# A change to a kernel

A Trainium2 kernel in raw Bass. Each change is traced through the code before it is run; then its result is given, and at the end why.

## The inputs

The reference program's inputs, by name, type and shape:

~~~text
x: float32 [256, 1024]
src: int32 [8192]
dst: int32 [8192]
L0_gnn_W_hh: float32 [2048, 1024]
L0_gnn_b_hh: float32 [1024]
L0_gnn_W_oo: float32 [2048, 1024]
L0_gnn_b_oo: float32 [1024]
L0_gnn_W_ho: float32 [2048, 1024]
L0_gnn_b_ho: float32 [1024]
L0_gnn_W_a: float32 [1024, 1]
L0_gnn_b_a: float32 [1]
L0_gnn_W_hn: float32 [2048, 1024]
L0_gnn_b_hn: float32 [1024]
L0_gnn_W_on: float32 [2048, 1024]
L0_gnn_b_on: float32 [1024]
L0_ffn_hasher_w: float32 [32, 1024]
L0_ffn_keys: float32 [256, 32]
L0_ffn_values_down: float32 [256, 1024, 32]
L0_ffn_values_up: float32 [256, 32, 1024]
L0_ffn_scale: float32 [1]
~~~

## The kernel

This version passes the check below. Parts that the changes do not touch are left out, as marked.

~~~python
from contextlib import ExitStack
import concourse.bass as bass
from concourse import mybir
from concourse.alu_op_type import AluOpType as ALU
F32 = mybir.dt.float32
F32R = mybir.dt.float32r
BF16 = mybir.dt.bfloat16
F16 = mybir.dt.float16
I32 = mybir.dt.int32
U32 = mybir.dt.uint32
ACT = mybir.ActivationFunctionType
RMAX = bass.bass_isa.ReduceOp.max
P = 128
N = 256
NT = N // P
D = 1024
C = D // P
HALF = 512
NH = 64
PADN = N + 2 * NH
PADZ = N + NH
E = 8192
ET = E // P
HEAD = 6
FIRST_TILE = [0, 1, HEAD]
JT = ET - HEAD
NBK = 16
WN = JT + NBK
COLS = HEAD + WN
CHUNK = 4
REGS = 8
ROW = 80
CHUNKS = (JT + CHUNK - 1) // CHUNK
STACK_BASE = (64, 0, 128, 192)
STACK_HI = (0, 64, 0, 64)
STACK_BLOCK = (1, 0, 2, 3)
PART = 16
XP = 256
PD = 32
TOPK = 4
GX = 16
NG = XP // GX
UNIT = 4096
WUNITS = 20
SLOT_W = WUNITS // 2
LAST = SLOT_W + NG
EPS = 1e-5
NEVER = -3.0e38
BLOCKS = GX * PD // P
def gnn_ffn(nc, x, src, dst, W_hh, b_hh, W_oo, b_oo, W_ho, b_ho, W_a, b_a, W_hn, b_hn, W_on, b_on,
            hasher_w, keys, values_down, values_up, scale, out):
    ctx = ExitStack()
    with ctx:
        def sb(name, shape, dt=F32, where=ctx):
            return where.enter_context(nc.sbuf_tensor(name, shape, dt))
        def sem(name):
            return ctx.enter_context(nc.semaphore(name))
# ... lines 58 to 69 left out
        iota = sb("iota", [P, N])
        iota16 = sb("iota16", [P, N], F16)
        node = sb("node", [P, 2])
        block_pos = sb("block_pos", [P, 4])
# ... lines 74 to 86 left out
        segmax = sb("segmax", [P, N])
        segall = sb("segall", [P, N])
# ... lines 89 to 93 left out
        idx_col = sb("idx_col", [P, 2, ET])
# ... lines 95 to 119 left out
            tab_src = sb("tab_src", [P, 4, D], F32R, edge)
# ... lines 121 to 151 left out
        with ExitStack() as late:
            pT = sb("pT", [P, NT, N], F32, late)
            rden = sb("rden", [P, N], F32, late)
            with ExitStack() as pairs:
                head_src = sb("head_src", [P, HEAD, N], F16, pairs)
                head_dst = sb("head_dst", [P, 2, 2, N], F16, pairs)
                oh_dst = sb("oh_dst", [P, 2, WN, NH], F16, pairs)
            junk2 = oh_dst[:, 0, 0:16, :].bitcast(BF16).rearrange("p (s k) n -> p s (k n)", s=4)
            zT_hi = sb("zT_hi", [P, C, PADZ], F32R, late)
            zT_lo = sb("zT_lo", [P, C, PADZ], F32R, late)
        hT_sb = sb("hT_sb", [PD, N])
        top = sb("top", [P, NT, 8])
        topi = sb("topi", [P, NT, 8], U32)
        topf = sb("topf", [P, NT, 8])
        tope = sb("tope", [P, NT, 8])
        tsum = sb("tsum", [P, NT, 2])
        route = sb("route", [P, NT, XP])
        act_g = sb("act_g", [P, NT, GX * PD])
        gw = sb("gw", [P, NT, GX * PD])
        gT_hi = sb("gT_hi", [P, BLOCKS, N], F32R)
        gT_lo = sb("gT_lo", [P, BLOCKS, N], F32R)
        ps = ctx.enter_context(nc.psum_tensor("ps", [P, 8 * HALF], F32))
        def bank(b, n=1):
            return ps[:, b * HALF:(b + n) * HALF]
        def pairs_hl(b):
            return bank(4 + b)[0:NH, :].rearrange("p (k a n) -> p k a n", k=4, a=2)
        turned_cn = [[bank(4 * k + 2 * t, 2).rearrange("p (c n) -> p c n", c=C) for t in range(NT)]
                     for k in range(2)]
        high_cn = bank(4, 4).rearrange("p (c n) -> p c n", c=C)
        x_loaded = [sem(f"x_loaded{t}") for t in range(NT)]
        idx_loaded = sem("idx_loaded")
        small_loaded = sem("small_loaded")
        edge_loaded = sem("edge_loaded")
        first_batch = sem("first_batch")
        batch_loaded = sem("batch_loaded")
        loaded = [sem(f"loaded{s}") for s in range(2)]
        loaded_late = [sem(f"loaded_late{s}") for s in range(2)]
        hi_ready = [sem(f"hi_ready{s}") for s in range(2)]
        lo_ready = [sem(f"lo_ready{s}") for s in range(2)]
        used = [sem(f"used{s}") for s in range(2)]
        consts = sem("consts")
        pool_chain = sem("pool_chain")
        chain = sem("chain")
        var_ready = sem("var_ready")
        root_ready = sem("root_ready")
        norm_ready = sem("norm_ready")
        nfhi_ready = sem("nfhi_ready")
        nflo_ready = sem("nflo_ready")
        turned = sem("turned")
        turned_hi = sem("turned_hi")
# ... lines 202 to 226 left out
        headsrc_ready = sem("headsrc_ready")
# ... lines 228 to 232 left out
        tabhi_ready = sem("tabhi_ready")
        tablo_ready = sem("tablo_ready")
        onehot_ready = sem("onehot_ready")
        gap_ready = sem("gap_ready")
        gathered = sem("gathered")
        pen_ready = sem("pen_ready")
        dot_done = sem("dot_done")
        seg_done = sem("seg_done")
        segall_ready = sem("segall_ready")
        peak_done = sem("peak_done")
# ... lines 243 to 275 left out
        def pair_of(i):
            return (2, 0, 1, 2, 0, 2)[i]
        def rows(w, half, quarter):
            v = w[half * D:(half + 1) * D, :].rearrange("(p c) n -> p c n", c=C)
            return v[:, 4 * quarter:4 * quarter + 4, :]
# ... lines 281 to 286 left out
        def half(t, s, j, down=False):
            if down:
                return t[:, s, :].rearrange("p (n k) -> p n k", n=GX)[:, :, j * 4 * PD:(j + 1) * 4 * PD]
            return t[:, s, j * UNIT // 2:(j + 1) * UNIT // 2]
        def tokens(t3, c, t):
            return t3[:, c, NH:NH + P] if t == 0 else t3[:, c, 4 * NH:PADN]
        def token_columns(k, t):
            if t == 1:
                return ((4 * NH, 0, P),)
            return ((NH, NH, NH), (2 * NH, 0, NH)) if k == 0 else ((2 * NH, 0, P),)
        block = ctx.enter_context(nc.Block())
        @block.sync
        def _(sp):
# ... lines 300 to 302 left out
            for u in range(WUNITS):
                s, n = u % 2, u // 2
                if u == 16:
                    sp.wait_ge(seg_done, COLS)
                    for t in range(NT):
                        sp.dma_start(xt[:, t, :], x_v[:, t, :]).then_inc(x_again, 16)
                    sp.dma_start(hash_w[:], hasher_w).then_inc(hash_loaded, 16)
                    sp.dma_start(keys_n[:], keys.rearrange("(t p) w -> p t w", p=P)).then_inc(hash_loaded, 16)
                for j, there in enumerate((loaded, loaded_late)):
                    if n:
                        sp.wait_ge(lo_ready[s], 2 * n - 1 + j)
                    two = raw[:, s, :].rearrange("p (c n) -> p c n", c=4)[:, 2 * j:2 * j + 2, :]
                    sp.dma_start(two, unit_source[u][:, 2 * j:2 * j + 2, :]).then_inc(there[s], 16)
                if u == 1:
# ... lines 317 to 321 left out
                    sp.dma_start(wa_b, W_a.rearrange("n a -> (n a)").partition_broadcast(P)).then_inc(edge_loaded, 16)
            sp.wait_ge(lo_ready[0], 2 * SLOT_W)
            sp.dma_start(raw_down, down_v[:, 0:GX, :]).then_inc(loaded[0], 16)
            with sp.Fori(0, NG - 1) as g:
                sp.wait_ge(lo_ready[0], 2 * g + 2 * (SLOT_W + 1))
                sp.dma_start(raw_down, down_v[:, bass.ds((g + 1) * GX, GX), :]).then_inc(loaded[0], 16)
                sp.wait_ge(lo_ready[1], 2 * g + 2 * SLOT_W)
                sp.dma_start(raw_up[1], up_v[:, bass.ds(g * BLOCKS, BLOCKS), :]).then_inc(loaded[1], 16)
            sp.wait_ge(lo_ready[0], 2 * LAST)
            sp.dma_start(raw_up[0], up_v[:, (NG - 1) * BLOCKS:NG * BLOCKS, :]).then_inc(loaded[0], 16)
            out_v = out.rearrange("(t p) n -> p t n", p=P)
# ... lines 333 to 338 left out
        def _(pool):
# ... lines 340 to 343 left out
            def constant(ins):
                made[0] += 1
                ins.then_inc(consts, 1)
                pool.wait_ge(consts, made[0])
            nc.gpsimd.memset(ident[:], 0.0).then_inc(pool_chain, 1)
            nc.gpsimd.memset(sel_ones[:], 1.0).then_inc(pool_chain, 1)
            pool.wait_ge(pool_chain, 2)
            constant(nc.gpsimd.affine_select(out=ident[:], in_=ident[:], compare_op=ALU.not_equal, fill=1.0,
                                             base=0, pattern=[[-1, P]], channel_multiplier=1))
# ... lines 353 to 374 left out
            constant(nc.gpsimd.tensor_copy(ident16[:], ident[:]))
            constant(nc.gpsimd.memset(ones16[:], 1.0))
            constant(nc.gpsimd.affine_select(out=below16[:], in_=ones16[:], compare_op=ALU.is_gt, fill=0.0,
                                             base=0, pattern=[[1, P]], channel_multiplier=-1))
            def head_destinations(i):
                if i >= 3:
                    pool.wait_ge(gathered, i - 1)
                for b in range(4):
                    last = nc.gpsimd.tensor_scalar(ohx[:, i % 2, 4 + b, :], idx_b[:, 1, i * P:(i + 1) * P],
                                                   block_pos[:, b:b + 1], None, ALU.is_equal)
                last.then_inc(headdst_pool, 1)
            pool.wait_ge(batch_loaded, 32)
            head_destinations(1)
            head_destinations(2)
            pool.wait_ge(sorted_ready, 1)
            for n in range(CHUNKS):
                if n >= 2:
                    pool.wait_ge(permuted, n - 1)
                if 1 <= n <= HEAD - 3:
                    head_destinations(n + 2)
                for j in range(CHUNK * n, min(CHUNK * n + CHUNK, JT)):
                    last = nc.gpsimd.tensor_scalar(chunk_row[:, n % 2, j % CHUNK, :], iota16[:, 0:P], keep[:, 3, j:j + 1],
                                                   None, ALU.is_equal)
                last.then_inc(row_ready, 1)
            pool.wait_ge(decoded, 1)
            pool.wait_ge(gathered, HEAD)
            for w in range(WN):
                nc.gpsimd.tensor_scalar(same[:, w % 2, :], iota16[:, 1:NH + 1], slot_idx[:, 1, w:w + 1], None,
                                        ALU.is_equal).then_inc(win_same, 1)
                nc.gpsimd.tensor_scalar(oh_src[:, w, :], iota16[:, 1:NH + 1], slot_idx[:, 0, w:w + 1], None,
                                        ALU.is_equal).then_inc(win_src, 1)
                pool.wait_ge(win_same, w + 1)
                nc.gpsimd.tensor_scalar(pen[:, w, :], same[:, w % 2, :], 1.0, -NEVER,
                                        ALU.subtract, ALU.mult).then_inc(win_pen, 1)
            def pool_lo(s, n, parts=(0, 1), down=False):
                for j in parts:
                    pool.wait_ge(hi_ready[s], 2 * n + j + 1)
                    nc.gpsimd.tensor_tensor(half(wlo, s, j, down), half(raw, s, j, down),
                                            half(whi, s, j, down).bitcast(F32), ALU.subtract)\
                        .then_inc(lo_ready[s], 1)
            pool.wait_ge(seg_done, COLS)
            nc.gpsimd.partition_all_reduce(segall[:], segmax[:], P, RMAX).then_inc(segall_ready, 1)
            for i in range(HEAD):
                nc.gpsimd.tensor_scalar(head_src[:, i, :], iota16[:], idx_col[:, 0, i:i + 1], None,
                                        ALU.is_equal).then_inc(headsrc_ready, 1)
            nc.gpsimd.memset(ones[:], 1.0).then_inc(pool_chain, 1)
            pool.wait_ge(paired, 1)
            nc.gpsimd.memset(zT_hi[:, :, NH:2 * NH].bitcast(F32), 0.0).then_inc(z_zeroed, 1)
            nc.gpsimd.memset(zT_lo[:, :, NH:2 * NH].bitcast(F32), 0.0).then_inc(z_zeroed, 1)
            pool_lo(0, SLOT_W, down=True)
            pool_lo(0, SLOT_W + 1, parts=(0,), down=True)
        @block.scalar
        def _(act):
            for a, ends in enumerate((src, dst)):
                act.dma_start(idx_b[:, a, 0:P], ends[0:P].partition_broadcast(P)).then_inc(first_batch, 16)
            act.dma_start(idx_rows[:, 0, :], src.rearrange("(t p) -> t p", p=P)).then_inc(idx_loaded, 16)
            act.dma_start(idx_rows[:, 1, :], dst.rearrange("(t p) -> t p", p=P)).then_inc(idx_loaded, 16)
            def root(k, first, last):
                act.wait_ge(var_ready, k)
                nc.scalar.activation(ln[:, 1, first:last], ln[:, 0, first:last], ACT.Sqrt).then_inc(root_ready, 1)
            def turn_hi(k):
                for t in range(NT):
                    act.wait_ge(turned, NT * k + t + 1)
                    for to, at, w in token_columns(k, t):
                        last = nc.scalar.activation(nT_hi[:, :, to:to + w], turned_cn[k][t][:, :, at:at + w], ACT.Copy)
                    last.then_inc(turned_hi, 1)
            def hi(s, n, first=False, down=False, other=False, parts=(0, 1)):
                for j in parts:
                    act.wait_ge(loaded_late[s] if j and n < SLOT_W else loaded[s], 16 * n + 16)
                    if not first:
                        act.wait_ge(used[s], 2 * n + (0 if other else j - 1))
                    nc.scalar.activation(half(whi, s, j, down), half(raw, s, j, down), ACT.Copy)\
                        .then_inc(hi_ready[s], 1)
# ... lines 448 to 463 left out
            def table_hi(k, h):
                for t in range(NT):
                    if t == 0:
                        act.wait_ge(table_done, 2 * (k - 1) + h + 1)
                    else:
                        act.wait_ge(used[1], 4 * k + 2 * h + 2)
                    act.wait_ge(gathered, FIRST_TILE[k])
                    if k == 1 and h == 1:
                        act.wait_ge(sorted_ready, 1)
# ... lines 473 to 476 left out
            def rank_rows():
                act.wait_ge(ranked, 1)
                for k in range(2):
                    last = nc.scalar.activation(place[:, 8 * k:8 * k + 8, :].rearrange("p k j -> p (k j)"),
                                                bank(6 + k)[:, 0:8 * JT], ACT.Copy)
                nc.scalar.activation(total[:], bank(7)[:, HALF - NBK:HALF], ACT.Copy).then_inc(rank_out, 1)
# ... lines 483 to 492 left out
            for i in range(WN // 2):
# ... lines 494 to 496 left out
                else:
                    act.wait_ge(seg_done, HEAD)
                nc.scalar.activation(gap, bank(i % 2), ACT.Abs, bias=rel_neg[:, 0:1]).then_inc(gap_ready, 1)
                act.wait_ge(gap_ready, i + 1)
                if i >= 2:
                    act.wait_ge(gathered, HEAD + 2 * i - 2)
                nc.scalar.activation(ring[:, i % 2, :, :].rearrange("p n e -> p (n e)"), gap, ACT.Relu,
                                     bias=1.0, scale=-1.0).then_inc(onehot_ready, 1)
# ... lines 505 to 537 left out
            def silu(g):
                act.wait_ge(used[0], 2 * g + 2 * (SLOT_W + 1))
                nc.scalar.activation(act_g[:].rearrange("p t n -> p (t n)"), d_cols, ACT.Silu)\
                    .then_inc(silu_ready, 1)
            def gT_hi_part(g, to=gT_hi):
                act.wait_ge(gT_done, g + 1)
                nc.scalar.activation(to[:].rearrange("p b n -> p (b n)"), t_cols, ACT.Copy)\
                    .then_inc(gThi_ready, 1)
# ... lines 546 to 559 left out
        def _(dve):
            links = [0]
            def link(ins):
                links[0] += 1
                ins.then_inc(chain, 1)
                dve.wait_ge(chain, links[0])
            def lo(s, n, down=False, parts=(0, 1)):
                for j in parts:
                    dve.wait_ge(hi_ready[s], 2 * n + (j + 1))
                    nc.vector.tensor_tensor(half(wlo, s, j, down), half(raw, s, j, down),
                                            half(whi, s, j, down).bitcast(F32), ALU.subtract)\
                        .then_inc(lo_ready[s], 1)
            def layer_norm(k, tiles, meanwhile=None):
                for t in tiles:
                    if k == 1:
# ... lines 575 to 595 left out
                for t in tiles:
                    nc.vector.tensor_scalar(nf[:, t, :], xt[:, t, :], mv[:, t, 0:1], ln[:, 4, t:t + 1],
                                            ALU.subtract, ALU.mult).then_inc(norm_ready, 1)
            def turn_lo(k):
                for t in range(NT):
                    dve.wait_ge(turned_hi, NT * k + t + 1)
                    for to, at, w in token_columns(k, t):
                        last = nc.vector.tensor_tensor(nT_lo[:, :, to:to + w], turned_cn[k][t][:, :, at:at + w],
                                                       nT_hi[:, :, to:to + w].bitcast(F32), ALU.subtract)
                    last.then_inc(turned_lo, 1)
            def pick():
                dve.wait_ge(consts, 6)
                dve.wait_ge(first_batch, 32)
                for a in range(2):
                    for j, number in enumerate((row_no[:, 0:1], node[:, 1:2])):
                        last = nc.vector.tensor_scalar(head_pick[:, j * N + a * P:j * N + (a + 1) * P], idx_b[:, a, 0:P],
                                                       number, None, ALU.is_equal)
                last.then_inc(picker_ready, 1)
# ... lines 614 to 628 left out
            def head_onehot(i):
                dve.wait_ge(batch_loaded, 32)
                if i >= 3:
                    dve.wait_ge(gathered, i - 1)
                for b in range(4):
                    last = nc.vector.tensor_scalar(ohx[:, i % 2, b, :], idx_b[:, 0, i * P:(i + 1) * P],
                                                   block_pos[:, b:b + 1], None, ALU.is_equal)
                last.then_inc(head_ready, 1)
# ... lines 637 to 650 left out
            def bucket_counts():
                dve.wait_ge(counted, 1)
                link(nc.vector.tensor_copy(count16[:], bank(7)[0:JT, HALF - 2 * NBK:HALF - NBK]))
                nc.vector.tensor_tensor(earlier[:], count16[:].unsqueeze(2).to_broadcast([JT, NBK, JT]),
                                        below16[0:JT, 0:JT].unsqueeze(1).to_broadcast([JT, NBK, JT]), ALU.mult)\
                    .then_inc(counts_ready, 1)
# ... lines 657 to 677 left out
            def window_rows():
# ... lines 679 to 693 left out
                nc.vector.scalar_tensor_tensor(out=win_row[:, 3, 0:WN], in0=kind, scalar=float(N),
                                               in1=win_row[:, 2, 0:WN], op0=ALU.mult, op1=ALU.add).then_inc(pair_column, 1)
                dve.wait_ge(pair_column, 1)
                nc.vector.tensor_scalar(win_row[:, 3, 0:WN], win_row[:, 3, 0:WN], 2.0, None, ALU.mult).then_inc(windows_ready, 1)
            def chunk_columns(n):
                dve.wait_ge(sorted_ready, 1)
# ... lines 700 to 706 left out
                nc.vector.tensor_tensor(equal, iota16[:, 0:WN].unsqueeze(1).to_broadcast([P, count, WN]),
                                        keep[:, 2, some].unsqueeze(2).to_broadcast([P, count, WN]),
                                        ALU.is_equal).then_inc(equal_ready, 1)
                dve.wait_ge(equal_ready, n + 1)
                for a in range(2):
# ... lines 712 to 714 left out
            def decode():
                dve.wait_ge(permuted, CHUNKS)
                values = bank(6)[:, 0:2 * WN].rearrange("p (a w) -> p a w", a=2)
                nc.vector.tensor_copy(slot_idx16[:], values)
                nc.vector.tensor_copy(slot_idx[:], values).then_inc(decoded, 1)
# ... lines 720 to 726 left out
            dve.wait_ge(smallT, 1)
            nc.vector.tensor_copy(idx_col[:].rearrange("p a t -> p (a t)"), bank(6)[:, 0:2 * ET]).then_inc(small_ready, 1)
            lo(0, 2)
            def table_lo(k, h):
                tab = (tab_src, tab_dst)[h]
                for q in range(4):
                    at, b = STACK_HI[q], STACK_BLOCK[q]
                    dve.wait_ge(tabhi_ready, 8 * (k - 1) + 4 * h + q + 1)
                    nc.vector.tensor_tensor(tab[NH - at:P - at, b, :], bank(4 * h + 2 * (q // 2), 2)[at:at + NH, :],
                                            tab[at:at + NH, b, :].bitcast(F32), ALU.subtract).then_inc(tablo_ready, 1)
            def dot(i, q):
                dve.wait_ge(gathered, i + 1)
                nc.vector.scalar_tensor_tensor(out=bank(q, 2), in0=bank(q, 2), scalar=0.0, in1=wa_b[:],
                                               op0=ALU.max, op1=ALU.mult,
                                               accum_out=logit[:, i:i + 1]).then_inc(dot_done, 1)
            def edge_tile(i, q):
                dot(i, 2 * q)
                if i:
                    dve.wait_ge(seg_done, i)
                nc.vector.tensor_scalar(pen_head[:], iota[:], idx_col[:, 1, i:i + 1], NEVER,
                                        ALU.not_equal, ALU.mult).then_inc(pen_ready, 1)
                dve.wait_ge(pen_ready, i + 1)
                dve.wait_ge(dot_done, i + 1)
                nc.vector.scalar_tensor_tensor(out=segmax[:], in0=pen_head[:], scalar=logit[:, i:i + 1],
                                               in1=segmax[:], op0=ALU.add, op1=ALU.max).then_inc(seg_done, 1)
            dve.wait_ge(edge_loaded, 32)
            dve.wait_ge(small_ready, 1)
# ... lines 754 to 767 left out
            for i in range(1, HEAD):
# ... lines 769 to 771 left out
                chunk_columns(i + 1)
            lo(1, 4)
            for n in range(HEAD + 1, HEAD + 5):
                chunk_columns(n)
            lo(0, 5)
            for n in range(HEAD + 5, CHUNKS):
                chunk_columns(n)
            decode()
            table_lo(2, 0)
            lo(1, 5)
            window_rows()
            lo(0, 6)
            table_lo(2, 1)
            def block_columns(g):
                some = slice(g * REGS, min((g + 1) * REGS, WN))
                return nc.values_load_multi_w_load_instructions(
                    win_row[0:1, 2, some], engines=[dve.engine], min_val=0, max_val=3 * NH,
                    skip_runtime_bounds_check_because="three comparisons with 0 or 1 as result, times 64")[1]
            def window_peak(w, at):
                dve.wait_ge(win_pen, w + 1)
                dve.wait_ge(dot_done, HEAD + w + 1)
                dve.wait_ge(seg_done, HEAD + w)
                some = segmax[:, bass.ds(at, NH)]
                nc.vector.scalar_tensor_tensor(out=some, in0=pen[:, w, :], scalar=logit[:, HEAD + w:HEAD + w + 1],
                                               in1=some, op0=ALU.add, op1=ALU.max).then_inc(seg_done, 1)
            dve.wait_ge(windows_ready, 1)
            for w in range(WN):
                dot(HEAD + w, 2 + 2 * (w % 3))
                if w == 24:
                    lo(1, 6)
                if w:
                    window_peak(w - 1, at)
                if w % REGS == 0:
                    columns = block_columns(w // REGS)
                at = columns[w % REGS]
            window_peak(WN - 1, at)
            dve.wait_ge(seg_done, COLS)
            link(nc.vector.tensor_scalar(logit[:], logit[:], ba_b[:, 0:1], None, ALU.add))
            dve.wait_ge(segall_ready, 1)
            for i in range(HEAD):
                if i >= 4:
                    dve.wait_ge(peak_done, i - 3)
                nc.vector.scalar_tensor_tensor(out=junk2[:, i % 4, :], in0=iota[:], scalar=idx_col[:, 1, i:i + 1],
                                               in1=segall[:], op0=ALU.is_equal, op1=ALU.mult,
                                               accum_out=peak[:, i:i + 1]).then_inc(peak_done, 1)
            for w in range(WN):
                if w % REGS == 0:
                    columns = block_columns(w // REGS)
                if w in (24, 56):
                    lo(w // 56, 7)
                dve.wait_ge(peak_done, HEAD + w - 3)
                nc.vector.scalar_tensor_tensor(out=junk2[:, (HEAD + w) % 4, 0:NH], in0=iota[:, 1:NH + 1],
                                               scalar=slot_idx[:, 1, w:w + 1],
                                               in1=segall[:, bass.ds(columns[w % REGS], NH)], op0=ALU.is_equal,
                                               op1=ALU.mult, accum_out=peak[:, HEAD + w:HEAD + w + 1]).then_inc(peak_done, 1)
            dve.wait_ge(peak_done, COLS)
            link(nc.vector.tensor_scalar(peak[:], peak[:], ba_b[:, 0:1], None, ALU.add))
            nc.vector.tensor_tensor(peak[:], logit[:], peak[:], ALU.subtract).then_inc(diff_ready, 1)
            dve.wait_ge(ex_ready, 2)
            link(nc.vector.tensor_copy(ex_hi[:], ex_16[:]))
            nc.vector.tensor_tensor(ex_lo[:], ex[:], ex_hi[:], ALU.subtract).then_inc(ex_split, 1)
            dve.wait_ge(ex_split, 1)
            for i in range(HEAD):
                if i >= 2:
                    dve.wait_ge(head_paired, i - 1)
                for part, e in enumerate((ex_hi, ex_lo)):
                    last = nc.vector.tensor_scalar(head_dst[:, i % 2, part, :], iota16[:], idx_col[:, 1, i:i + 1],
                                                   e[:, i:i + 1], ALU.is_equal, ALU.mult)
                last.then_inc(headdst_ready, 1)
                if i == 1:
                    for n in range((WN + PART - 1) // PART):
                        some = slice(n * PART, min((n + 1) * PART, WN))
                        cols = slice(HEAD + some.start, HEAD + some.stop)
                        for part, e in enumerate((ex_hi, ex_lo)):
                            last = nc.vector.scalar_tensor_tensor(
                                out=oh_dst[:, part, some, :], in0=pen[:, some, :], scalar=0.0,
                                in1=e[:, cols].unsqueeze(2).to_broadcast([P, some.stop - some.start, NH]),
                                op0=ALU.is_equal, op1=ALU.mult)
                        last.then_inc(oh_ready, 1)
            for b in range(4):
                dve.wait_ge(pT_hi, b + 1)
                o = pT[(b % 2) * NH:(b % 2) * NH + NH, b // 2, :].rearrange("p (k n) -> p k n", k=4)
                nc.vector.tensor_tensor(o, pairs_hl(b)[:, :, 1, :], o, ALU.add).then_inc(pT_ready, 1)
            dve.wait_ge(den_ready, 1)
            link(nc.vector.tensor_scalar(rden[:], bank(6)[:, 0:N], 1e-30, None, ALU.max))
            link(nc.vector.reciprocal(rden[:], rden[:]))
            for t in range(NT):
                last = nc.vector.tensor_tensor(pT[:, t, :], pT[:, t, :], rden[:], ALU.mult)
            last.then_inc(pTn_ready, 1)
            dve.wait_ge(hash_turned, 1)
            nc.vector.tensor_copy(hashT[:].rearrange("p c w -> p (c w)"), bank(7)[:, 0:C * PD])
            nc.vector.tensor_copy(keysT[:], bank(7)[0:PD, XP:2 * XP]).then_inc(hash_ready, 1)
            lo(0, 8)
            dve.wait_ge(zhi_ready, 1)
            nc.vector.tensor_tensor(zT_lo[:, :, 0:NH], high_cn[:, :, 0:NH], zT_hi[:, :, 0:NH].bitcast(F32),
                                    ALU.subtract)
            nc.vector.tensor_tensor(zT_lo[:, :, 2 * NH:PADZ], high_cn[:, :, NH:N],
                                    zT_hi[:, :, 2 * NH:PADZ].bitcast(F32), ALU.subtract).then_inc(zlo_ready, 1)
            lo(1, 8)
            lo(0, 9)
            lo(1, 9)
            dve.wait_ge(x_again, 16 * NT)
            for t in range(NT):
# ... lines 875 to 907 left out
            def weigh(g):
                dve.wait_ge(silu_ready, g + 1)
                for t in range(NT):
                    w = route[:, t, bass.ds(g * GX, GX)].unsqueeze(2).to_broadcast([P, GX, PD])
                    last = nc.vector.tensor_tensor(gw[:, t, :].rearrange("p (n w) -> p n w", n=GX),
                                                   act_g[:, t, :].rearrange("p (n w) -> p n w", n=GX), w, ALU.mult)
                last.then_inc(gw_ready, 1)
            def gT_lo_part(g, to=gT_lo, part_hi=gT_hi):
                dve.wait_ge(gThi_ready, g + 1)
                nc.vector.tensor_tensor(to[:].rearrange("p b n -> p (b n)"), bank(6, 2),
                                        part_hi[:].rearrange("p b n -> p (b n)").bitcast(F32), ALU.subtract)\
                    .then_inc(gTlo_ready, 1)
            weigh(0)
            dve.wait_ge(lo_ready[0], 2 * (SLOT_W + 1) + 1)
            lo(0, SLOT_W + 1, down=True, parts=(1,))
            for t in range(NT):
# ... lines 924 to 934 left out
            for n in range(2 * NT):
                t, cols = n // 2, slice((n % 2) * HALF, (n % 2 + 1) * HALF)
                dve.wait_ge(summed, n + 1)
                nc.vector.scalar_tensor_tensor(out=xt[:, t, cols], in0=bank(n), scalar=scale_b[:, 0:1],
                                               in1=xt[:, t, cols], op0=ALU.mult, op1=ALU.add).then_inc(out_ready, 1)
        @block.tensor
        def _(pe):
            def transpose(o, i):
                k = i.shape[0]
                return nc.tensor.transpose(o, i, ident[0:k, 0:k])
            def turn(k):
                for t in range(NT):
                    pe.wait_ge(norm_ready, k * NT + t + 1)
                    for c in range(C):
                        last = transpose(turned_cn[k][t][:, c, :],
                                         nf[:, t, :].rearrange("p (q c) -> p c q", c=C)[:, c, :])
                    last.then_inc(turned, 1)
# ... lines 952 to 966 left out
            def three(o, a_hi, a_lo, b_hi, b_lo, start, stop):
                nc.tensor.matmul(o, a_hi, b_hi, start=start, stop=False)
                nc.tensor.matmul(o, a_lo, b_hi, start=False, stop=False)
                return nc.tensor.matmul(o, a_hi, b_lo, start=False, stop=stop)
            def add_bias(o, rows, g, start=True, stop=False):
                cols = slice(g * HALF, (g + 1) * HALF)
                nc.tensor.matmul(o, rows, bias_hi[:, cols], start=start, stop=False)
                return nc.tensor.matmul(o, rows, bias_lo[:, cols], start=False, stop=stop)
            w_hi = [whi[:, s, :].rearrange("p (c n) -> p c n", c=4) for s in range(2)]
            w_lo = [wlo[:, s, :].rearrange("p (c n) -> p c n", c=4) for s in range(2)]
            def window_values(k, g, most):
                some = slice(g * REGS, min((g + 1) * REGS, WN))
                return nc.values_load_multi_w_load_instructions(
                    win_row[0:1, k, some], engines=[pe.engine], min_val=0, max_val=most,
                    skip_runtime_bounds_check_because="a count of 0 to 3 of comparisons, times a constant")[1]
            def gather(q, hot, a, b):
                for h in range(2):
                    nc.tensor.matmul(bank(q + h), hot[:, 0, :], src_rows[:, bass.ds(a + h * HALF, HALF)],
                                     start=True, stop=False)
                    last = nc.tensor.matmul(bank(q + h), hot[:, 1, :], dst_rows[:, bass.ds(b + h * HALF, HALF)],
                                            start=False, stop=True)
                last.then_inc(gathered, 1)
            def gather_head(i):
                q, oh = 2 * pair_of(i), ohx[:, i % 2, :, :]
                for side, tab in enumerate((tab_src, tab_dst)):
                    for n, b in enumerate(STACK_BLOCK):
                        if i == 1:
                            pe.wait_ge(tablo_ready, 4 * side + n + 1)
                        for h in range(2):
                            last = nc.tensor.matmul(bank(q + h), oh[:, 4 * side + b, :],
                                                    tab[:, b, h * HALF:(h + 1) * HALF],
                                                    start=side == 0 and n == 0, stop=side == 1 and n == 3)
                last.then_inc(gathered, 1)
            def count_buckets():
                pe.wait_ge(bucket_ready, 1)
                for k in range(NBK):
                    last = nc.tensor.matmul(bank(7)[0:JT, HALF - 2 * NBK + k:HALF - 2 * NBK + k + 1],
                                            in_bucket[:, k, :], ones16[:, 0:1], start=True, stop=True)
                last.then_inc(counted, 1)
            def rank_edges():
                pe.wait_ge(counts_ready, 1)
                nc.tensor.matmul(bank(7)[:, HALF - NBK:HALF], ones16[0:JT, :], count16[:], start=True, stop=True)
                for k in range(2):
                    some = slice(8 * k, 8 * k + 8)
                    o = bank(6 + k)[:, 0:8 * JT]
                    nc.tensor.matmul(o, below16[:], in_bucket[:, some, :].rearrange("p k j -> p (k j)"),
                                     start=True, stop=False)
                    last = nc.tensor.matmul(o, ones16[0:JT, :], earlier[:, some, :].rearrange("p k j -> p (k j)"),
                                            start=False, stop=True)
                last.then_inc(ranked, 1)
            def permute(n):
                pe.wait_ge(row_ready, n + 1)
                pe.wait_ge(col_ready, n + 1)
                for j in range(CHUNK * n, min(CHUNK * n + CHUNK, JT)):
                    last = nc.tensor.matmul(bank(6)[:, 0:2 * WN], chunk_row[:, n % 2, j % CHUNK, :],
                                            chunk_col[:, n % 2, j % CHUNK, :], start=j == 0, stop=j == JT - 1)
                last.then_inc(permuted, 1)
            def spread(i):
                if i >= 2:
                    pe.wait_ge(gap_ready, i - 1)
                for n in range(4):
                    w, a = 2 * i + n // 2, n % 2
                    last = nc.tensor.matmul(bank(i % 2)[:, n * P:(n + 1) * P],
                                            slot_idx16[:, a, w:w + 1].to_broadcast([P, P]), ident16[:],
                                            start=True, stop=True)
                last.then_inc(bcast_done, 1)
            def between(k, h, c):
                if k == 1 and h == 0 and c == 3:
                    count_buckets()
                if k == 1 and h == 0 and c == 6:
                    rank_edges()
                if k == 2 and h == 0:
                    permute(HEAD - 1 + c)
                if k == 2 and h == 1 and c == C // 2 - 1:
                    pe.wait_ge(tablo_ready, 12)
                    pe.wait_ge(decoded, 1)
                    spread(0)
                    spread(1)
            def project(k, h):
# ... lines 1046 to 1049 left out
                def add(c, t):
                    s, cc = c // 4, c % 4
                    for g in range(2):
                        last = three(bank(4 * h + 2 * t + g), tokens(nT_hi, c, t), tokens(nT_lo, c, t),
                                     w_hi[s][:, cc, g * HALF:(g + 1) * HALF],
                                     w_lo[s][:, cc, g * HALF:(g + 1) * HALF],
                                     start=h == 0 and c == 0, stop=c == C - 1)
                    return last
                def ready(c):
                    if c % 2 == 0:
                        pe.wait_ge(lo_ready[c // 4], 2 * (2 * k + h) + (c % 4) // 2 + 1)
                together = C if h == 0 else C // 2
                for c in range(together):
# ... lines 1063 to 1080 left out
            for h in range(2):
                for s in range(2):
                    if h == 0:
                        pe.wait_ge(featlo_ready, s + 1)
                    for cc in range(4):
                        if cc % 2 == 0:
                            pe.wait_ge(lo_ready[s], 2 * h + cc // 2 + 1)
                        c = 4 * s + cc
                        for g in range(2):
# ... lines 1090 to 1101 left out
            for g in range(2):
                last = add_bias(bank(4 + g), sel[:, 0, :], g, start=False, stop=True)
            last.then_inc(gathered, 1)
            pe.wait_ge(turned_lo, NT)
            pe.wait_ge(small_ready, 1)
# ... lines 1107 to 1139 left out
            def node_bias(t):
                first = (3 * P + NH, 4 * P)[t]
                for g in range(2):
                    add_bias(bank(2 * t + g), sel_cols[:, first:first + P], g)
            pe.wait_ge(gap_ready, WN // 2)
            node_bias(0)
            def new_nodes(aT_hi, aT_lo, columns, u, first_kind, stop=False, parts=(0, 1)):
                s = u % 2
                tiles = tuple(enumerate(columns[:1] if first_kind else columns[1:]))
                def add(t, at, j):
                    for c in (4 * s + 2 * j, 4 * s + 2 * j + 1):
                        for g in range(2):
                            last = three(bank(2 * t + g), aT_hi[:, c, at:at + P], aT_lo[:, c, at:at + P],
                                         w_hi[s][:, c % 4, g * HALF:(g + 1) * HALF],
                                         w_lo[s][:, c % 4, g * HALF:(g + 1) * HALF],
                                         start=False, stop=stop and c == C - 1)
                    return last
                if stop:
                    for t, at in tiles:
                        for j in parts:
                            if t == 0:
                                pe.wait_ge(lo_ready[s], 2 * (u // 2) + j + 1)
                            last = add(t, at, j)
                            if t == 1:
                                last.then_inc(used[s], 1)
                        if t == 0:
                            last.then_inc(nodes_done, 1)
                    return
                for j in parts:
                    pe.wait_ge(lo_ready[s], 2 * (u // 2) + j + 1)
                    for t, at in tiles:
                        last = add(t, at, j)
                    last.then_inc(used[s], 1)
            own = (2 * NH, 0, 4 * NH)
            messages = (0, NH, 3 * NH)
            new_nodes(nT_hi, nT_lo, own, 12, True)
            new_nodes(nT_hi, nT_lo, own, 13, True)
            pe.wait_ge(dot_done, COLS)
            node_bias(1)
            new_nodes(nT_hi, nT_lo, own, 14, False)
            new_nodes(nT_hi, nT_lo, own, 15, False, parts=(0,))
            for b in range(4):
                nc.tensor.matmul(bank(4 + b), sel[0:1, 1, :], sel_cols[0:1, P:P + HALF], start=True, stop=False)
            def pair_head(i):
                pe.wait_ge(headsrc_ready, i + 1)
                pe.wait_ge(headdst_ready, i + 1)
                for b in range(4):
                    last = nc.tensor.matmul(pairs_hl(b), head_src[:, i, b * NH:(b + 1) * NH],
                                            head_dst[:, i % 2, :, :].rearrange("p a (k n) -> p k a n", k=4),
                                            start=False, stop=False)
                last.then_inc(head_paired, 1)
            def pair_windows(n):
                pe.wait_ge(oh_ready, n * REGS // PART + 1)
                columns = window_values(3, n, 6 * N + 6 * NH)
                for w in range(n * REGS, min((n + 1) * REGS, WN)):
                    last = nc.tensor.matmul(bank(4, 4)[0:NH, bass.ds(columns[w % REGS], 2 * NH)], oh_src[:, w, :],
                                            oh_dst[:, :, w, :], start=False, stop=False)
                return last
            pe.wait_ge(win_src, WN)
            for i in range(2):
                pair_head(i)
            for n in range((WN + REGS - 1) // REGS):
                pair_windows(n)
            for i in range(2, HEAD):
# ... lines 1204 to 1247 left out
            def down(g):
                for c in range(C):
                    if c % 4 == 0:
                        pe.wait_ge(lo_ready[0], 2 * g + (2 * SLOT_W + c // 4 + 1))
                    for t in range(NT):
                        cols = slice((2 + 2 * t) * NH, (4 + 2 * t) * NH)
                        last = three(bank(4 + t), nT_hi[:, c, cols], nT_lo[:, c, cols],
                                     down_hi[:, c, :, :], down_lo[:, c, :, :], start=c == 0, stop=c == C - 1)
                    if c % 4 == 3:
                        last.then_inc(used[0], 1)
            def turn_group(g):
                pe.wait_ge(gw_ready, g + 1)
                for b in range(BLOCKS):
                    for t in range(NT):
                        last = transpose(ps[:, 6 * HALF + b * N + t * P:6 * HALF + b * N + (t + 1) * P],
                                         gw[:, t, b * P:(b + 1) * P])
                last.then_inc(gT_done, 1)
            def up_block(s, b, t, h, aT_hi, aT_lo, stop=False):
                return three(bank(2 * t + h), aT_hi[:, b, t * P:(t + 1) * P], aT_lo[:, b, t * P:(t + 1) * P],
                             w_hi[s][:, b, h * HALF:(h + 1) * HALF], w_lo[s][:, b, h * HALF:(h + 1) * HALF],
                             start=False, stop=stop)
            def up(g, part):
                pe.wait_ge(lo_ready[1], 2 * g + (2 * SLOT_W + part + 1))
                for b in (2 * part, 2 * part + 1):
                    for t in range(NT):
                        for h in range(2):
                            last = up_block(1, b, t, h, gT_hi, gT_lo)
                last.then_inc(used[1], 1)
# ... lines 1276 to 1293 left out
            pe.wait_ge(gTlo_ready, NG)
            pe.wait_ge(lo_ready[0], 2 * LAST + 2)
            for t in range(NT):
                for h in range(2):
# ... lines 1298 to 1300 left out
_INS = ['x', 'src', 'dst', 'L0_gnn_W_hh', 'L0_gnn_b_hh', 'L0_gnn_W_oo', 'L0_gnn_b_oo', 'L0_gnn_W_ho', 'L0_gnn_b_ho',
        'L0_gnn_W_a', 'L0_gnn_b_a', 'L0_gnn_W_hn', 'L0_gnn_b_hn', 'L0_gnn_W_on', 'L0_gnn_b_on', 'L0_ffn_hasher_w',
        'L0_ffn_keys', 'L0_ffn_values_down', 'L0_ffn_values_up', 'L0_ffn_scale']
def kernel(**inputs):
# ... lines 1305 to 1310 left out
    for name in _INS:
        a = _np.ascontiguousarray(inputs[name])
        arrays[f"in_{name}_dram"] = a
        args.append(nc.dram_tensor(f"in_{name}_dram", a.shape, _mybir.dt.from_np(a.dtype), kind="ExternalInput").ap())
    out = nc.dram_tensor("out_0_dram", (N, D), _mybir.dt.float32, kind="ExternalOutput").ap()
# ... lines 1316 to 1319 left out
~~~

## The check

Each version is built for the chip and then run in the instruction-level simulator with its race detector on. The run must end, and the outputs must be finite and agree with the reference within bounds. A version can fail by a data race, a semaphore race, a deadlock, NaN or inf, wrong values, a read of memory that it has not written, or a refusal by the build. The simulator fills memory that was never written with NaN and refuses most reads of bytes that still belong to an earlier tile.

## Change 1, to the kernel above

~~~diff
--- before.py
+++ after.py
@@ -28,7 +28,7 @@
 WN = JT + NBK
 COLS = HEAD + WN
 CHUNK = 4
-REGS = 8
+REGS = 16
 ROW = 80
 CHUNKS = (JT + CHUNK - 1) // CHUNK
 STACK_BASE = (64, 0, 128, 192)
@@ -177,6 +177,7 @@
             return bank(4 + b)[0:NH, :].rearrange("p (k a n) -> p k a n", k=4, a=2)
         turned_cn = [[bank(4 * k + 2 * t, 2).rearrange("p (c n) -> p c n", c=C) for t in range(NT)]
                      for k in range(2)]
+        peaks_of = bank(7)[:, 0:N]
         high_cn = bank(4, 4).rearrange("p (c n) -> p c n", c=C)
         x_loaded = [sem(f"x_loaded{t}") for t in range(NT)]
         idx_loaded = sem("idx_loaded")
@@ -412,11 +413,17 @@
                     nc.gpsimd.tensor_tensor(half(wlo, s, j, down), half(raw, s, j, down),
                                             half(whi, s, j, down).bitcast(F32), ALU.subtract)\
                         .then_inc(lo_ready[s], 1)
+            def head_sources(some):
+                for i in some:
+                    nc.gpsimd.tensor_scalar(head_src[:, i, :], iota16[:], idx_col[:, 0, i:i + 1], None,
+                                            ALU.is_equal).then_inc(headsrc_ready, 1)
+            pool.wait_ge(gathered, COLS)
+            head_sources(range(2))
             pool.wait_ge(seg_done, COLS)
             nc.gpsimd.partition_all_reduce(segall[:], segmax[:], P, RMAX).then_inc(segall_ready, 1)
-            for i in range(HEAD):
-                nc.gpsimd.tensor_scalar(head_src[:, i, :], iota16[:], idx_col[:, 0, i:i + 1], None,
-                                        ALU.is_equal).then_inc(headsrc_ready, 1)
+            pool_lo(0, 7)
+            pool_lo(1, 7, parts=(0,))
+            head_sources(range(2, HEAD))
             nc.gpsimd.memset(ones[:], 1.0).then_inc(pool_chain, 1)
             pool.wait_ge(paired, 1)
             nc.gpsimd.memset(zT_hi[:, :, NH:2 * NH].bitcast(F32), 0.0).then_inc(z_zeroed, 1)
@@ -808,21 +815,20 @@
             dve.wait_ge(seg_done, COLS)
             link(nc.vector.tensor_scalar(logit[:], logit[:], ba_b[:, 0:1], None, ALU.add))
             dve.wait_ge(segall_ready, 1)
+            link(nc.vector.tensor_copy(peaks_of, segall[:]))
             for i in range(HEAD):
                 if i >= 4:
                     dve.wait_ge(peak_done, i - 3)
                 nc.vector.scalar_tensor_tensor(out=junk2[:, i % 4, :], in0=iota[:], scalar=idx_col[:, 1, i:i + 1],
-                                               in1=segall[:], op0=ALU.is_equal, op1=ALU.mult,
+                                               in1=peaks_of, op0=ALU.is_equal, op1=ALU.mult,
                                                accum_out=peak[:, i:i + 1]).then_inc(peak_done, 1)
             for w in range(WN):
                 if w % REGS == 0:
                     columns = block_columns(w // REGS)
-                if w in (24, 56):
-                    lo(w // 56, 7)
                 dve.wait_ge(peak_done, HEAD + w - 3)
                 nc.vector.scalar_tensor_tensor(out=junk2[:, (HEAD + w) % 4, 0:NH], in0=iota[:, 1:NH + 1],
                                                scalar=slot_idx[:, 1, w:w + 1],
-                                               in1=segall[:, bass.ds(columns[w % REGS], NH)], op0=ALU.is_equal,
+                                               in1=peaks_of[:, bass.ds(columns[w % REGS], NH)], op0=ALU.is_equal,
                                                op1=ALU.mult, accum_out=peak[:, HEAD + w:HEAD + w + 1]).then_inc(peak_done, 1)
             dve.wait_ge(peak_done, COLS)
             link(nc.vector.tensor_scalar(peak[:], peak[:], ba_b[:, 0:1], None, ALU.add))
@@ -848,6 +854,8 @@
                                 in1=e[:, cols].unsqueeze(2).to_broadcast([P, some.stop - some.start, NH]),
                                 op0=ALU.is_equal, op1=ALU.mult)
                         last.then_inc(oh_ready, 1)
+            dve.wait_ge(lo_ready[1], 2 * 7 + 1)
+            lo(1, 7, parts=(1,))
             for b in range(4):
                 dve.wait_ge(pT_hi, b + 1)
                 o = pT[(b % 2) * NH:(b % 2) * NH + NH, b // 2, :].rearrange("p (k n) -> p k n", k=4)
@@ -1178,6 +1186,7 @@
             node_bias(1)
             new_nodes(nT_hi, nT_lo, own, 14, False)
             new_nodes(nT_hi, nT_lo, own, 15, False, parts=(0,))
+            pe.wait_ge(peak_done, COLS)
             for b in range(4):
                 nc.tensor.matmul(bank(4 + b), sel[0:1, 1, :], sel_cols[0:1, P:P + HALF], start=True, stop=False)
             def pair_head(i):
~~~

### Trace

1. The diff, hunk by hunk.
 - `REGS` 8 to 16: window column blocks on DVE and PE, and the `oh_ready` index in `pair_windows`.
 - `peaks_of = bank(7)[:, 0:N]`: new view, 1024 bytes of PSUM bank 7.
 - Pool: `head_sources(range(2))` moves ahead, after `gathered >= COLS`. `pool_lo(0, 7)` and `pool_lo(1, 7, parts=(0,))` are new after the all-reduce, then `head_sources(range(2, HEAD))`.
 - DVE: a linked copy `segall` to `peaks_of`. Both peak loops read `peaks_of`. The two `lo(.., 7)` calls leave the window loop.
 - DVE: after the head destinations, `dve.wait_ge(lo_ready[1], 2 * 7 + 1)` and `lo(1, 7, parts=(1,))`.
 - PE: `pe.wait_ge(peak_done, COLS)` before the starting matmuls on banks 4 to 7.

2. Constants: ET = 64, JT = 58, WN = 74, COLS = 80. With REGS = 16 there are five blocks: 0-15, 16-31, 32-47, 48-63, 64-73. The last slice ends at `min(80, 74)` = 74. `pair_windows(n)` waits for `oh_ready >= n * 16 // 16 + 1`, so 1, 2, 3, 4, 5. DVE increments it `(74 + 15) // 16` = 5 times, once per 16 windows. Block n reads exactly chunk n, and the counts meet.

3. Does a longer block overwrite a register still in use? In the DVE dot loop at w = 16, `window_peak(15, at)` comes before `columns = block_columns(1)`. The same holds at w = 64. The final `window_peak(73, at)` uses index 73 % 16 = 9, present in the ten-entry last block. In the peak loop the load precedes the use at w = 0, 16 and 64. Overwriting is closed.

4. Are there enough registers? A DVE block holds 16 values, and up to 32 if the old list lives while the new one is loaded. PE's `gather` takes two columns, `a` and `b`, so a pair of lists is 32 values, perhaps 64 during replacement. The PE window loop is left out, and the Trainium skill does not give the register count. No printed line shows a refusal. This remains a risk.

5. Is bank 7 free when `peaks_of` is written? Window dots use `2 + 2 * (w % 3)`: w = 71 uses banks 6-7, w = 72 banks 2-3, w = 73 banks 4-5. DVE's `dot` for index 79 waits for `gathered >= 80`, so all gather matmuls are complete. Each `window_peak` waits for its `dot_done`, and DVE then waits for `seg_done >= COLS`, so its own in-place writes to bank 7 are complete too. The copy also follows `segall_ready`. `link` waits for the copy before the first peak reads it, which covers the same-engine dependency.

6. Does another engine touch bank 7 during the peaks? The Trainium skill's PSUM page forbids two engines on one bank and quadrant at once, even at disjoint columns. PE after `dot_done >= COLS` runs `node_bias(1)` on banks 2-3 and `new_nodes` for units 14 and 15 on `2 * t + g` with t = 1, again banks 2-3. Its next visible access is `bank(4 + b)`, which now waits for `peak_done >= 80`. The printed ACT work near this phase is `gap` on banks 0-1, over before the peaks, and SBUF splits. The new PE wait closes the conflict.

7. Operands: the peak instruction has `iota` in SBUF and `peaks_of` in PSUM, so one PSUM tensor input, which VectorE allows. The copy writes fp32. A dynamic column is at most 192, and 192 + 64 = 256 = N. The 256 columns are all written by the copy before any read. `junk2` slots: window w waits for `peak_done >= w + 3`, which covers index w + 2, the previous user of slot (6 + w) % 4. That held across the removed `lo` calls and does not depend on them.

8. Unit 14 is slot 0, n = 7. `pool_lo(0, 7)` waits for `hi_ready[0] >= 15`, then 16, and raises `lo_ready[0]` to 15 and 16. Earlier, DVE `lo(0, 6)` raised it to 13 and 14 before the window dots; Pool has waited for `seg_done >= COLS`, later in DVE's stream. ACT's `hi(0, 7)` waits for `used[0]` 13 and 14, so PE has finished each half of unit 12 before it is rewritten. PE waits for 15 and 16; SP refills for unit 16 at the same two values. All are met by the right increments.

9. Unit 15 is slot 1. `lo(1, 6)` ran at w = 24, before `seg_done` reached COLS, so values 13 and 14 precede Pool's 15. DVE waits for 15, then for `hi_ready[1] >= 16`, and makes 16. SP's second half for unit 17 waits for 16, so `raw` half 1 stays intact. SP's first half waits for 15, and Pool reads only half 0. The two writers are ordered by the explicit wait.

10. Could DVE's `lo(0, 8)` raise `lo_ready[0]` before Pool's second increment for unit 14? ACT's part 0 of unit 16 needs only `used[0] >= 15`, which by itself would allow it. However, Pool signals `lo_ready[1]` 15 after the unit 14 work in its queue. The GPSIMD page warns that consecutive Pool instructions do not form a barrier among cores, but it also says that an instruction completes only when all eight cores are done, and DVE waits for this 15 before `lo(0, 8)`.

11. A second chain for step 10: PE's `new_nodes(..., 14, False)` waits for `lo_ready[0] >= 16` before it runs part 1, and then runs unit 15 part 0 and the pair matmuls. DVE reaches `lo(0, 8)` after `pT_hi` and `den_ready`, products of the later pair work. With no DVE increment possible before that, PE's wait for 16 needs both Pool increments. The semaphore race closes.

12. Deadlock: Pool waits for `hi_ready[0]` 16 and `hi_ready[1]` 15. The old DVE loop needed all four halves before `diff_ready`, so ACT's order supplies them without the exponentials. `hi(1, 7)` needs `used[1]` 13 and 14, from unit 13, ahead of the new PE wait. Peaks need nothing from PE after the dots. PE's pair heads 0 and 1 need Pool's first two one-hots; heads 2 to 5 come after unit 15 part 0, which Pool supplies first.

13. DVE's late half comes after head destination 5, which waits for `head_paired >= 4`, meaning `pair_head(3)`. PE's unit 15 part 1 is in left-out lines at or after the `range(2, HEAD)` loop. A cycle would need it before `pair_head(3)`; no printed line puts it there. SP stalled at unit 17's second half holds back no input of that DVE path, since `x_again` and `hash_w` are issued at u = 16.

14. Early `head_src[:, 0:2]`: the late scope reuses edge memory. `pT` is 2048 bytes and `rden` 1024, so the two slices occupy late offsets 3072 to 4095. DVE may still be reading `wa_b` in the last dots, and the line that places it is left out. If `tab_src` (16 KiB) starts the edge scope, those bytes are table bytes, last read by PE gathers, and `gathered >= 80` closes it. The start of the edge scope is left out, so the address remains open. `idx_col` and `iota16` are ready long before. Heads 2 to 5 still follow `seg_done >= COLS`.

15. Weighing: no certain fault appears. The possible ones are a race of the early `head_src` write with a late edge reader, then register exhaustion at REGS = 16, then a cycle through the unseen unit 15 part 1. The riskiest new access in view is `peaks_of` in bank 7, closed by `pe.wait_ge(peak_done, COLS)`. A pass is the forecast.

Verdict before the run: it passes the check (chance of passing: 75 in 100).

### Result

The version passed the check. It also gave the right result on a Trainium2 chip.

## Why change 1 passed

A near version failed with a data race:

~~~text
RaceCondition: Single-core race (core 0)
WRITE(head_src) without proper synchronization with prior op READ(tab_src) which is DVE instruction #175, but this WRITE is only synchronized with DVE instructions through #172.
Prior Instruction I-1514 : DVE TensorTensor wait:S[tabhi_ready]>=11 out=[dt.float32r@tab_src_set+264192:[[4096, 64], [1, 1024]]] in=[dt.float32@ps_set+1024:[[4096, 64], [1, 1024]], dt.float32@tab_src_set+2048:[[4096, 64], [1, 1024]]] op=AluOpType.subtract  update:S[tablo_ready]++1
[cut]
~~~

From that version to this one:

~~~diff
--- before.py
+++ after.py
@@ -414,12 +414,16 @@
                                             half(whi, s, j, down).bitcast(F32), ALU.subtract)\
                         .then_inc(lo_ready[s], 1)
-            for i in range(HEAD):
-                nc.gpsimd.tensor_scalar(head_src[:, i, :], iota16[:], idx_col[:, 0, i:i + 1], None,
-                                        ALU.is_equal).then_inc(headsrc_ready, 1)
-            nc.gpsimd.memset(ones[:], 1.0).then_inc(pool_chain, 1)
+            def head_sources(some):
+                for i in some:
+                    nc.gpsimd.tensor_scalar(head_src[:, i, :], iota16[:], idx_col[:, 0, i:i + 1], None,
+                                            ALU.is_equal).then_inc(headsrc_ready, 1)
+            pool.wait_ge(gathered, COLS)
+            head_sources(range(2))
             pool.wait_ge(seg_done, COLS)
             nc.gpsimd.partition_all_reduce(segall[:], segmax[:], P, RMAX).then_inc(segall_ready, 1)
             pool_lo(0, 7)
             pool_lo(1, 7, parts=(0,))
+            head_sources(range(2, HEAD))
+            nc.gpsimd.memset(ones[:], 1.0).then_inc(pool_chain, 1)
             pool.wait_ge(paired, 1)
             nc.gpsimd.memset(zT_hi[:, :, NH:2 * NH].bitcast(F32), 0.0).then_inc(z_zeroed, 1)
~~~

The weakest place is the early write of `head_src` slices 0 and 1, because `head_src` shares bytes with `tab_src`, a table used earlier; the message does not say which slice it caught. `pool.wait_ge(gathered, COLS)` protects it.

The near version had the whole `head_src` loop right after `pool_lo`, with neither `gathered >= COLS` nor `seg_done >= COLS` before it. Its message names the pair: the `head_src` write and the `tab_src` read in DVE #175, the subtract waiting for `tabhi_ready >= 11`. That is `table_lo(2, 0)` at q = 2, since 8 + 0 + 2 + 1 = 11. Pool was ordered only through #172.

The new wait reaches that read through PE. At k = 2, h = 1, c = 3, PE executes `pe.wait_ge(tablo_ready, 12)`. The subtract's own increment is the eleventh, so it has finished before PE goes on to the later gathers that bring `gathered` to 80. The final gather count also covers PE's table reads. In the kernel before the change, `pool.wait_ge(seg_done, COLS)` stood before the loop, and it still guards slices 2 to 5.

The rule, that a write to reused bytes must be ordered after the earlier read, comes from the message. For bank 7, the PSUM page's bank rule is kept by PE's `pe.wait_ge(peak_done, COLS)` on the printed accesses.

The trace in hindsight. Steps 6 and 14 decided it. Step 14 picked the right write and wait, but credited only PE gathers and missed the DVE subtract, closed through `tablo_ready >= 12`; it left the place open. Step 6 is false where it puts units 14 and 15 on "t = 1, again banks 2-3": with `first_kind` False, `enumerate(columns[1:])` gives t = 0 and t = 1, so they write banks 0 to 3. Bank 7 is still not among them, so the step's conclusion stands. Step 10 is false: "needs only used[0] >= 15"; `hi` also waits for `loaded[0] >= 16 * 8 + 16` = 144. The pass settles the doubts on `wa_b`, register count at `REGS = 16` and the unseen unit 15 part 1 for this version. The message's offset, 2048 four-byte elements or byte 8192 of the row, makes it likely that the late scope does not start where `tab_src` starts: `head_src` would then end at byte 6143. Steps 4, 13 and 14 rested on left-out lines.

To carry over. When a write into reused memory moves earlier, list every engine that read the old buffer, and follow the new wait through the other engine's own waits to each of those reads, not just to the last reader.
